# Expert-choice schedule rebalanced (five tiles chosen ahead, four in the first two-chunk run), with VectorE sharing the weight products of the fill slot

A Trainium2 kernel in raw Bass, reviewed for correctness before it was run.

## The reference

~~~python
import numpy as np
import jax
import jax.numpy as jnp
def _softmax(x, axis=-1):
    return jax.nn.softmax(x, axis=axis)
def _gelu(x):
    return jax.nn.gelu(x, approximate=True)
def _silu(x):
    return jax.nn.silu(x)
def _sigmoid(x):
    return jax.nn.sigmoid(x)
def _layernorm(x, axis=-1, eps=1e-05):
    m = jnp.mean(x, axis=axis, keepdims=True)
    v = jnp.var(x, axis=axis, keepdims=True)
    return (x - m) / jnp.sqrt(v + eps)
def _scatter_add(tgt, idx, src, axis=0):
    return tgt.at[idx].add(src)
def _segment_sum(src, seg, n):
    return jax.ops.segment_sum(src, seg, n)
kernel_name = 'mk_xattn_ffn_d1_seqx_r4_768578'
def setup_inputs(seed: int=0):
    np.random.seed(seed)
    _w = jnp.asarray
    def _rec_inputs():
        import jax
        import jax.numpy as jnp
        _rk = jax.random.key(seed)
        x = -0.0002928 + 1 * jax.random.normal(jax.random.fold_in(_rk, 1), (4, 512, 256), jnp.float32)
        _lenS = 512 - jax.random.randint(jax.random.fold_in(_rk, 7), (4,), 0, max(1, 512 // 4) + 1, jnp.int32)
        _lenS2 = 512 - jax.random.randint(jax.random.fold_in(_rk, 8), (4,), 0, max(1, 512 // 4) + 1, jnp.int32)
        _ctx_1024P = jax.random.normal(jax.random.fold_in(_rk, 11), (4, 16, 256), jnp.float32)
        _ctx_1024c = jax.random.dirichlet(jax.random.fold_in(_rk, 511), 0.3 * jnp.ones((16,), jnp.float32), (4, 512))
        _ctx_1024t = jnp.einsum('bsk,bkd->bsd', _ctx_1024c, _ctx_1024P)
        _ctx_1024t = _ctx_1024t * jax.lax.rsqrt(jnp.mean(jnp.square(_ctx_1024t)) + 1e-12) * 0.953939
        ctx_1024 = -1.39393e-06 + 0.999914 * (_ctx_1024t + 0.3 * jax.random.normal(jax.random.fold_in(_rk, 611), (4, 512, 256), jnp.float32))
        return (x, ctx_1024)
    x, ctx_1024 = _rec_inputs()
    def _L0_xattn_setup():
        import jax, jax.numpy as jnp
        import numpy as np
        H = 16
        D_MODEL = 256
        D_K = D_MODEL // H
        def _split_heads(x, B, S):
            return x.reshape(B, S, H, D_K).transpose(0, 2, 1, 3)
        key = jax.random.key(seed)
        ks = jax.random.split(key, 11)
        B, S, D = (2, 512, D_MODEL)
        sc = 1.0 / np.sqrt(D)
        return {'query': jax.random.normal(ks[0], (B, S, D), jnp.float32), 'key': jax.random.normal(ks[1], (B, S, D), jnp.float32), 'value': jax.random.normal(ks[2], (B, S, D), jnp.float32), 'Wq': jax.random.normal(ks[3], (D, D), jnp.float32) * sc, 'bq': jnp.zeros((D,), jnp.float32), 'Wk': jax.random.normal(ks[4], (D, D), jnp.float32) * sc, 'bk': jnp.zeros((D,), jnp.float32), 'Wv': jax.random.normal(ks[5], (D, D), jnp.float32) * sc, 'bv': jnp.zeros((D,), jnp.float32), 'Wo': jax.random.normal(ks[6], (D, D), jnp.float32) * sc, 'bo': jnp.zeros((D,), jnp.float32)}
    _L0_xattn_all = _L0_xattn_setup()
    _L0_xattn_in = {k: v for k, v in _L0_xattn_all.items() if k in ('Wq', 'bq', 'Wk', 'bk', 'Wv', 'bv', 'Wo', 'bo')}
    del _L0_xattn_all
    def _L0_ffn_setup():
        import jax, jax.numpy as jnp
        import numpy as np
        EPS = 1e-05
        HEADS = 8
        DIM_KEY = 128
        K = 16
        NUM_KEYS = 64
        key = jax.random.key(seed)
        ks = jax.random.split(key, 5)
        B, T, D = (1, 256, 256)
        x = jax.random.normal(ks[0], (B, T, D), dtype=jnp.float32)
        norm_w = jnp.ones((D,), dtype=jnp.float32)
        wq = jax.random.normal(ks[1], (D, DIM_KEY * HEADS * 2), dtype=jnp.float32) * 0.02
        keys = jax.random.normal(ks[2], (HEADS, NUM_KEYS, 2, DIM_KEY), dtype=jnp.float32) * 0.02
        expert_down = jax.random.normal(ks[3], (NUM_KEYS * NUM_KEYS, D), dtype=jnp.float32) * 0.02
        expert_up = jax.random.normal(ks[4], (NUM_KEYS * NUM_KEYS, D), dtype=jnp.float32) * 0.02
        return {'x': x, 'norm_w': norm_w, 'wq': wq, 'keys': keys, 'expert_down': expert_down, 'expert_up': expert_up}
    _L0_ffn_all = _L0_ffn_setup()
    _L0_ffn_in = {k: v for k, v in _L0_ffn_all.items() if k in ('norm_w', 'wq', 'keys', 'expert_down', 'expert_up')}
    del _L0_ffn_all
    return {'x': x, 'ctx_1024': ctx_1024, 'L0_xattn_Wq': _L0_xattn_in['Wq'], 'L0_xattn_bq': _L0_xattn_in['bq'], 'L0_xattn_Wk': _L0_xattn_in['Wk'], 'L0_xattn_bk': _L0_xattn_in['bk'], 'L0_xattn_Wv': _L0_xattn_in['Wv'], 'L0_xattn_bv': _L0_xattn_in['bv'], 'L0_xattn_Wo': _L0_xattn_in['Wo'], 'L0_xattn_bo': _L0_xattn_in['bo'], 'L0_ffn_norm_w': _L0_ffn_in['norm_w'], 'L0_ffn_wq': _L0_ffn_in['wq'], 'L0_ffn_keys': _L0_ffn_in['keys'], 'L0_ffn_expert_down': _L0_ffn_in['expert_down'], 'L0_ffn_expert_up': _L0_ffn_in['expert_up']}
def reference(x, ctx_1024, L0_xattn_Wq, L0_xattn_bq, L0_xattn_Wk, L0_xattn_bk, L0_xattn_Wv, L0_xattn_bv, L0_xattn_Wo, L0_xattn_bo, L0_ffn_norm_w, L0_ffn_wq, L0_ffn_keys, L0_ffn_expert_down, L0_ffn_expert_up):
    import jax
    import jax.numpy as jnp
    def _L0_xattn_ref(query, key, value, Wq, bq, Wk, bk, Wv, bv, Wo, bo):
        import jax, jax.numpy as jnp
        import numpy as np
        H = 16
        D_MODEL = 256
        D_K = D_MODEL // H
        def _split_heads(x, B, S):
            return x.reshape(B, S, H, D_K).transpose(0, 2, 1, 3)
        B, S, D = query.shape
        q = _split_heads(query @ Wq + bq, B, S)
        k = _split_heads(key @ Wk + bk, B, key.shape[1])
        v = _split_heads(value @ Wv + bv, B, value.shape[1])
        scores = jnp.einsum('bhqd,bhkd->bhqk', q, k) / jnp.sqrt(jnp.asarray(D_K, q.dtype))
        p_attn = jax.nn.softmax(scores, axis=-1)
        x = jnp.einsum('bhqk,bhkd->bhqd', p_attn, v)
        x = x.transpose(0, 2, 1, 3).reshape(B, S, H * D_K)
        return x @ Wo + bo
    def _L0_ffn_ref(x, norm_w, wq, keys, expert_down, expert_up):
        import jax, jax.numpy as jnp
        import numpy as np
        EPS = 1e-05
        HEADS = 8
        DIM_KEY = 128
        K = 16
        NUM_KEYS = 64
        B, T, D = x.shape
        inv = jax.lax.rsqrt(jnp.mean(x * x, axis=-1, keepdims=True) + EPS)
        x_norm = x * inv * norm_w
        q = (x_norm @ wq).reshape(B, T, HEADS, 2, DIM_KEY)
        sim = jnp.einsum('bthpd,hkpd->pbthk', q, keys)
        s1, i1 = jax.lax.top_k(sim[0], K)
        s2, i2 = jax.lax.top_k(sim[1], K)
        all_idx = (i1[..., :, None] * NUM_KEYS + i2[..., None, :]).reshape(B, T, HEADS, K * K)
        all_scores = (s1[..., :, None] + s2[..., None, :]).reshape(B, T, HEADS, K * K)
        final_scores, pk = jax.lax.top_k(all_scores, K)
        final_idx = jnp.take_along_axis(all_idx, pk, axis=-1)
        wd = expert_down[final_idx]
        wu = expert_up[final_idx]
        hidden = jnp.einsum('btd,bthkd->bthk', x_norm, wd)
        hidden = jax.nn.gelu(hidden, approximate=False)
        hidden = hidden * jax.nn.relu(final_scores)
        out = jnp.einsum('bthk,bthkd->btd', hidden, wu)
        return out
    x = x + _L0_xattn_ref(_layernorm(x, axis=-1), ctx_1024, ctx_1024, L0_xattn_Wq, L0_xattn_bq, L0_xattn_Wk, L0_xattn_bk, L0_xattn_Wv, L0_xattn_bv, L0_xattn_Wo, L0_xattn_bo)
    x = x + _L0_ffn_ref(_layernorm(x, axis=-1), L0_ffn_norm_w, L0_ffn_wq, L0_ffn_keys, L0_ffn_expert_down, L0_ffn_expert_up)
    return x
_drawn_inputs = setup_inputs
def setup_inputs(seed=0):
    import zlib
    import numpy as np
    out = dict(_drawn_inputs(seed))
    spreads = {'L0_xattn_bq': (0.0, 0.382),
     'L0_xattn_bk': (0.0, 0.8),
     'L0_xattn_bv': (0.0, 0.1),
     'L0_xattn_bo': (0.0, 0.1),
     'L0_ffn_norm_w': (1.0, 0.6)}
    factors = {'L0_ffn_wq': 5.106,
     'L0_ffn_keys': 5.09,
     'L0_ffn_expert_down': 5.131,
     'L0_ffn_expert_up': 5.021}
    for name, (base, spread) in spreads.items():
        noise = np.random.default_rng([zlib.crc32(name.encode()), seed]).standard_normal(out[name].shape)
        drawn = base * np.exp(spread * noise) if base else spread * noise
        out[name] = jnp.asarray(drawn.astype(out[name].dtype))
    for name, factor in factors.items():
        out[name] = (out[name] * factor).astype(out[name].dtype)
    return out
~~~

## The kernel before

This version passed the check below.

Parts that the change does not touch are left out, as marked.

~~~python
import numpy as np
import concourse.bass as bass
from concourse import mybir
from contextlib import ExitStack
F32 = mybir.dt.float32
BF16 = mybir.dt.bfloat16
I32 = mybir.dt.int32
U32 = mybir.dt.uint32
ALU = mybir.AluOpType
ACT = mybir.ActivationFunctionType
AX = mybir.AxisListType
B, S, D = 4, 512, 256
NT = B * S
P = 128
KD = D // P
H, DK = 16, 16
HG = 4
NG = B * H // HG
TB = S // P
NSLOT = 6
QPART = (0, 0, 1, 1, 0, 2)
KPART = (0, 1, 0, 1, 2, 0)
SK = NSLOT * DK
MR = 2
EPS = 1e-5
FH, NK, TOPK = 8, 64, 16
NE = NK * NK
HP = FH * 2
JL = NE // P
TILES = NT // P
CH = 2
TC = CH * P
TK = 16
BPT = P // TK
ROWS = [TOPK // (a + 1) for a in range(TOPK)]
NC = sum(ROWS)
SEGS = []
# ... lines 38 to 42 left out
GONE = float(np.float32(-3.0e38))
PBITS, LOW = 25, 6
# ... lines 45 to 53 left out
def build(nc, x, ctx_in, Wq, bq, Wk, bk, Wv, bv, Wo, bo, norm_w, wq, keys, down, up, out):
    ctx = ExitStack()
    with ctx:
        def sem(name):
            return ctx.enter_context(nc.semaphore(name))
        parts_d = nc.dram_tensor("parts_d", (B, 2, 3, D, S), BF16, kind="Internal").ap()
        mrow_d = nc.dram_tensor("mrow_d", (NG, MR * HG, S), BF16, kind="Internal").ap()
        x1_d = nc.dram_tensor("x1_d", (NT, D), F32, kind="Internal").ap()
        xn_d = nc.dram_tensor("xn_d", (P, KD, NT + P), F32, kind="Internal").ap()
        downT_d = nc.dram_tensor("downT_d", (P, KD, JL, P), F32, kind="Internal").ap()
        tok_d = nc.dram_tensor("tok_d", (TILES * P, 5 * P), BF16, kind="Internal").ap()
        WORDS = 53200
        mem = Arena(ctx.enter_context(nc.sbuf_tensor("mem", [P, WORDS], F32)), WORDS)
        psum = [ctx.enter_context(nc.psum_tensor(f"bank{i}", [P, 512], F32)) for i in range(8)]
# ... lines 68 to 128 left out
        wq_sb = [mem.take(KD * 2 * P).rearrange("p (k n) -> p k n", k=KD) for _ in range(2)]
        ky_sb = [mem.take(2 * P).rearrange("p (c d) -> p c d", c=2) for _ in range(2)]
        wqT = mem.take(2 * KD * P).rearrange("p (c k f) -> p c k f", c=2, k=KD)
        kyT = mem.take(2 * NK).rearrange("p (c n) -> p c n", c=2)
        mem.at = mark
        downT = mem.take(KD * JL * P).rearrange("p (k j e) -> p k j e", k=KD, j=JL)
        up_sb = mem.take(JL * D).rearrange("p (j d) -> p j d", j=JL)
        iota = mem.take(P * TK // 2, BF16).rearrange("p (c t) -> p c t", c=P)
        coef = [mem.take(JL * TC).rearrange("p (j t) -> p j t", j=JL) for _ in range(2)]
        xm = [mem.take(KD * TC).rearrange("p (k t) -> p k t", k=KD) for _ in range(2)]
        oh = [mem.take(P * TK // 2, BF16).rearrange("p (c t) -> p c t", c=P) for _ in range(2)]
        oj = [mem.take(JL * TK // 2, BF16).rearrange("p (c t) -> p c t", c=JL) for _ in range(2)]
        ow = [mem.take(3 * JL * TK // 2, BF16).rearrange("p (w c t) -> p w c t", w=3, c=JL) for _ in range(2)]
        gm = [mem.take(2 * TC).rearrange("p (j t) -> p j t", j=2) for _ in range(4)]
        tokT = [mem.take(5 * P // 2, BF16).rearrange("p (c t) -> p c t", c=5) for _ in range(4)]
        outT = mem.take(KD * TC).rearrange("p (k t) -> p k t", k=KD)
        xr = mem.take(CH * D).rearrange("p (t d) -> p t d", t=CH)
        SLOTS = NG + 5
        NA = 6
        TASKS = ([("search", h) for h in range(FH)] + [("candidates", 0)] + [("choose", s) for s in range(4)] +
                 [("keys", 0)] + [("extract", s) for s in range(4)])
        def spread(n_tiles, first, steps):
            n = n_tiles * len(TASKS)
            return [(first + t * (steps - first) // n, t // len(TASKS), *TASKS[t % len(TASKS)]) for t in range(n)]
        def choice_start(tile):
            return 2 * HG + 2 * tile
        choice = {}
        for _t in range(NA):
            for _s, _, _kind, _i in spread(1, 5, 32):
                choice.setdefault((choice_start(_t) + _s // 16, _s % 16), []).append((_t, _kind, _i))
        before = [(0, "xT", (0, 0)), (0, "xT", (0, 1)), (0, "cT", (0, 0)), (0, "cT", (0, 1)), (0, "proj", (0, 0)),
                  (0, "proj", (0, 1)), (0, "proj", (0, 2)), (0, "proj", (0, 3)), (0, "v", (0, 0)), (0, "v", (0, 1))]
        plan = []
        for g in range(SLOTS):
            b, r = g // HG, g % HG
            ev = []
            if 1 <= g <= NG:
# ... lines 166 to 178 left out
            if g % 2 == 0 and g >= choice_start(0):
                tile = (g - choice_start(0)) // 2
                if tile < NA:
                    ev += [(1, "sim", (tile, 0)), (2, "sim", (tile, 1))]
                if 1 <= tile <= NA:
                    ev.append((6, "tok", tile - 1))
            if g < JL // 2:
                ev.append((7, "down", g))
            if g < HP // 2:
# ... lines 188 to 192 left out
        def place(name, index):
            e = order[(name, index)]
            return e % 2, e // 2, psum[6 + e % 2]
        def wait_taken(eng, name, index):
            bank, n, _ = place(name, index)
            eng.wait_ge(misc_read[bank], n + 1)
        def wait_filled(eng, name, index):
            bank, n, ps = place(name, index)
            eng.wait_ge(misc_full[bank], n + 1)
            return ps, misc_read[bank]
        consts = sem("consts")
# ... lines 204 to 232 left out
        HBN = 8
# ... lines 234 to 239 left out
        xm_ld = [sem(f"xm_ld{i}") for i in range(2)]
        xr_ld = sem("xr_ld")
        sim_mm = sem("sim_mm")
        sim_ev = sem("sim_ev")
        dve_step = sem("dve_step")
        pool_step = sem("pool_step")
        st1 = sem("st1")
        cix = sem("cix")
        key = sem("key")
        dec_w = sem("dec_w")
        dec = sem("dec")
        wsp = sem("wsp")
        tok_mm = sem("tok_mm")
        tok_ev = sem("tok_ev")
        tok_wr = sem("tok_wr")
        tokT_ld = [sem(f"tokT_ld{i}") for i in range(4)]
        oh_rdy = sem("oh_rdy")
        ow_rdy = sem("ow_rdy")
        c_mm = sem("c_mm")
        c_ev = sem("c_ev")
        g_mm = sem("g_mm")
        g_act = sem("g_act")
        m_rdy = sem("m_rdy")
        o_mm = sem("o_mm")
        ot_ev = sem("ot_ev")
        fin_mm = sem("fin_mm")
        fin_add = sem("fin_add")
        out_wr = sem("out_wr")
        def sim_filled(eng, tile):
            if isinstance(tile, int) and tile < NA:
                if tile >= 0:
                    wait_filled(eng, "sim", (tile, 1))
            else:
                eng.wait_ge(sim_mm, tile * 2 - (2 * NA - 2))
        def sim_taken(eng, tile):
            if isinstance(tile, int) and tile < NA:
                wait_taken(eng, "sim", (tile, 0))
                wait_taken(eng, "sim", (tile, 1))
            else:
                eng.wait_ge(sim_ev, tile * 2 - (2 * NA - 2))
        def tok_filled(eng, tile):
            if isinstance(tile, int) and tile < NA:
                if tile >= 0:
                    wait_filled(eng, "tok", tile)
            else:
                eng.wait_ge(tok_mm, tile - (NA - 1))
        def at_least(eng, s, value):
            if isinstance(value, int) and value <= 0:
                return
            eng.wait_ge(s, value)
        class Steps:
            def __init__(self, eng, s):
                self.eng, self.s, self.n = eng, s, 0
            def count(self, instruction):
                instruction.then_inc(self.s, 1)
                self.n += 1
                return self.n
            def after(self, n):
                self.eng.wait_ge(self.s, n)
            def all(self):
                if self.n:
                    self.after(self.n)
            def restart(self):
                if self.n:
                    self.after(self.n)
                    self.eng.sem_clear(self.s)
                    self.n = 0
        def runs(eng, run):
            run(-1, 1, NA, 1, -1)
            run(0, 2, NA + 1, 3, 0)
            with eng.Fori(0, 2) as i:
                run(i * 2 + 2, 2, i * 3 + (NA + 4), 3, None)
            run(6, 1, TILES, 0, 6)
            run(7, 1, TILES, 0, 7)
            run(8, 1, TILES, 0, 8)
        def on(k, lo, hi):
            return k is None or lo <= k <= hi
        def walk(k0, n_slots, t0, n_tiles, kk0):
            tasks = spread(n_tiles, 0, 16 * n_slots)
            turned = t0 - 2 if kk0 in (None, 0, 6) else t0 - 1
            for x in range(16 * n_slots):
                sl = x // 16
                kk = None if kk0 is None else kk0 + sl
                par = (0 if kk0 is None else kk0) + sl
                now = {"tasks": [(t0 + t, kind, i) for s, t, kind, i in tasks if s == x],
                       "fetch": [t0 + (t + 1) for s, t, kind, i in tasks if s == x and (kind, i) == ("search", 4)],
                       "mult": [(t0 + (t + 1), x - s) for s, t, kind, i in tasks
                                if x - s in (0, 1) and (kind, i) == ("choose", 3)],
                       "turn": [t0 + t for s, t, kind, i in tasks if s + 3 == x and (kind, i) == ("extract", 3)]}
                if x == 2 and kk0 in (None, 0, 6):
                    now["turn"].insert(0, t0 - 1)
                if now["turn"]:
                    turned = now["turn"][-1]
                now["turned"] = turned
                yield x % 16, k0 + sl, par % 2, kk, now
        def back(k, par, kk, q, lag):
            q -= lag
            if q >= 0:
                return k, par, kk, q
            return k - 1, 1 - par, None if kk is None else kk - 1, q + 16
        block = ctx.enter_context(nc.Block())
        @block.sync
        def _(sp):
# ... lines 343 to 398 left out
            def load_sim_input(tile):
                if not isinstance(tile, int) or tile > 0:
                    sim_filled(sp, tile - 1)
                sp.dma_start(xs, xn_d[:, :, bass.ds(tile * P, P)]).then_inc(xs_ld, 16)
            def store_choice(tile):
                if isinstance(tile, int) and tile < NA:
                    wait_taken(sp, "tok", tile)
                else:
                    sp.wait_ge(tok_ev, tile - (NA - 1))
                sp.dma_start(tok_d[bass.ds(tile * P, P), :], tokS.rearrange("p c t -> p (c t)")).then_inc(tok_wr, 16)
            load_x(0)
# ... lines 410 to 415 left out
            for g in range(SLOTS):
# ... lines 417 to 427 left out
                if r == 3 and b >= 1:
                    store_half(b - 1, 0)
                    store_half(b - 1, 1)
                if g < JL // 2:
                    wait_taken(sp, "down", g)
                    sp.dma_start(downT_d[:, :, 2 * g:2 * g + 2, :], dT[g % 2]).then_inc(dT_wr[g % 2], 16)
                tile = (g + 1 - choice_start(0)) // 2
                if g == choice_start(tile) - 1 and 0 <= tile < NA:
                    for e in range(2):
                        sp.wait_ge(xn_wr[e], 16 * (tile // TB + 1))
                    load_sim_input(tile)
                if g == choice_start(tile) and 1 <= tile <= NA:
                    store_choice(tile - 1)
            for s in (*x1_wr, xn_wr[0]):
                sp.wait_ge(s, 16 * B)
            sp.wait_ge(xn_wr[1], 16 * (B + 1))
            for s in dT_wr:
                sp.wait_ge(s, 16 * (JL // 4))
            sp.wait_ge(tok_wr, 16 * NA)
            sp.sem_inc(phase, 1)
            sp.wait_ge(phase, 5)
            def load_choice(tile, r):
                if isinstance(tile, int):
                    at_least(sp, ow_rdy, (tile - 3) * BPT)
                sp.wait_ge(tok_wr, (tile + 1) * 16)
                sp.dma_start(tokT[r].rearrange("p c t -> p (c t)"), tok_d[bass.ds(tile * P, P), :]).then_inc(tokT_ld[r], 16)
            load_choice(0, 0)
            load_sim_input(NA)
            load_choice(1, 1)
            JQ = JL // 4
            for i in range(4):
                sp.dma_start(downT[:, :, i * JQ:(i + 1) * JQ, :], downT_d[:, :, i * JQ:(i + 1) * JQ, :]).then_inc(dt_ld[i], 16)
            for i in range(4):
                src = up.rearrange("(p j) d -> p j d", j=JL)[:, i * JQ:(i + 1) * JQ, :]
                sp.dma_start(up_sb[:, i * JQ:(i + 1) * JQ, :], src).then_inc(up_ld[i], 16)
            def run(*where):
                for q, k, par, kk, now in walk(*where):
                    if q == 0 and on(kk, 1, 8):
                        at_least(sp, out_wr, (k - 1) * 16)
                        sp.dma_start(xr, x1_d[bass.ds((k - 1) * TC, TC), :].rearrange("(t p) d -> p t d", p=P))\
                          .then_inc(xr_ld, 16)
                    if q == 2 and on(kk, -1, 6):
                        at_least(sp, g_mm, k * 16)
                        sp.dma_start(xm[1 - par], xn_d[:, :, bass.ds((k + 1) * TC, TC)]).then_inc(xm_ld[1 - par], 16)
                    for tile in now["turn"]:
                        store_choice(tile)
                    for tile in now["fetch"]:
                        load_sim_input(tile)
                    if q == 6 and on(kk, 1, 8):
                        sp.wait_ge(fin_add, k)
                        dst = out.rearrange("b s d -> (b s) d")[bass.ds((k - 1) * TC, TC), :]
                        sp.dma_start(dst.rearrange("(t p) d -> p t d", p=P), xr).then_inc(out_wr, 16)
                    if q == 6 and on(kk, 0, 6):
                        load_choice(k * 2 + 3, 3 if par == 0 else 1)
                    if q == 15 and on(kk, -1, 5):
                        load_choice(k * 2 + 4, 0 if par == 0 else 2)
            runs(sp, run)
            sp.wait_ge(out_wr, 8 * 16)
        @block.gpsimd
        def _(pool):
# ... lines 488 to 506 left out
            def candidate_numbers(u):
                at_least(pool, st1, (u + 1) * FH)
                at_least(pool, key, u)
                if isinstance(u, int) and u == 0:
                    pool.wait_ge(pcd, 1)
                steps.all()
                ii = i16
                n0 = steps.count(nc.gpsimd.tensor_tensor(i64, ii[:, :, 0, :], k64.unsqueeze(2).to_broadcast([P, FH, TOPK]),
                                                         ALU.mult))
                steps.after(n0)
                for a, rows, n, at in SEGS:
# ... lines 518 to 537 left out
            def first_rstd(b):
                pool.wait_ge(ln_stat, 8 * (b + 1))
                nc.gpsimd.tensor_scalar(rstd[0], mv[:, :, 1], EPS, None, ALU.add).then_inc(ln_rstd, 1)
                pool.wait_ge(ln_rstd, 2 * b + 1)
                nc.gpsimd.tensor_tensor(rstd[1], rstd[0], half, ALU.pow).then_inc(ln_rstd, 1)
            def split_projection(b, n):
# ... lines 544 to 546 left out
                if b or n >= 2:
                    pool.wait_ge(part_wr[(n + 2) % 4], 16 * (b if n < 2 else b + 1))
                nc.gpsimd.tensor_copy(c[:, 0, :], f).then_inc(split, 1)
                pool.wait_ge(split, 4 * e + 1)
# ... lines 551 to 555 left out
            def second_scale(n):
# ... lines 557 to 559 left out
                if n:
                    pool.wait_ge(e_out, 2 * n)
                nc.gpsimd.tensor_scalar(a, mve[:, :, 1], EPS, None, ALU.add).then_inc(e_scale, 1)
                pool.wait_ge(e_scale, base + 1)
                nc.gpsimd.tensor_tensor(r, a, half[:, 0:CH], ALU.pow).then_inc(e_scale, 1)
                pool.wait_ge(e_scale, base + 2)
                nc.gpsimd.tensor_tensor(v1, mve[:, :, 1], r, ALU.mult).then_inc(e_scale, 1)
                pool.wait_ge(e_scale, base + 3)
                nc.gpsimd.tensor_tensor(v2, v1, r, ALU.mult).then_inc(e_scale, 1)
                pool.wait_ge(e_scale, base + 4)
                nc.gpsimd.tensor_scalar(v3, v2, EPS, None, ALU.add).then_inc(e_scale, 1)
                pool.wait_ge(e_scale, base + 5)
                nc.gpsimd.tensor_tensor(v2, v3, half[:, 0:CH], ALU.pow).then_inc(e_scale, 1)
                pool.wait_ge(e_scale, base + 6)
                nc.gpsimd.tensor_tensor(s2, v2, r, ALU.mult).then_inc(e_fin, 1)
            first_rstd(0)
            for n in range(4):
                split_projection(0, n)
            for g in range(SLOTS):
                b, r = g // HG, g % HG
                tile = (g - choice_start(0)) // 2
                ends = g == choice_start(tile) + 1 and 0 <= tile < NA
                if r == 0 and b + 1 < B:
                    first_rstd(b + 1)
# ... lines 584 to 596 left out
            pool.wait_ge(phase, 5)
            numbers = coef[0].rearrange("p j t -> p (j t)")[:, 0:P * TK].bitcast(I32).rearrange("p (c t) -> p c t", c=P)
            nc.gpsimd.iota(numbers, pattern=[[1, P], [0, TK]], base=0, channel_multiplier=0).then_inc(iconst, 1)
            pool.wait_ge(iconst, 1)
            nc.gpsimd.tensor_copy(iota, numbers).then_inc(iconst, 1)
            def weigh(c, par, q):
                pool.wait_ge(oh_rdy, c * 2 + 2)
                at_least(pool, c_mm, c - 1)
                i0 = oj[q % 2].unsqueeze(1).to_broadcast([P, 3, JL, TK])
                t0 = q % BPT * TK
                i1 = tokT[2 * (1 - par) + q // BPT][:, 2:5, t0:t0 + TK].unsqueeze(2).to_broadcast([P, 3, JL, TK])
                nc.gpsimd.tensor_tensor(ow[q % 2], i0, i1, ALU.mult).then_inc(ow_rdy, 1)
            def run(*where):
                steps.restart()
                for q, k, par, kk, now in walk(*where):
                    for tile, kind, i in now["tasks"]:
                        if kind == "candidates":
                            candidate_numbers(tile)
                    if on(kk, -1, 6):
                        weigh((k + 1) * 16 + q, par, q)
                    for tile, kind, i in now["tasks"]:
                        if (kind, i) == ("extract", 3):
                            weight_parts(tile)
            runs(pool, run)
        @block.scalar
        def _(act):
            act.wait_ge(w_ld, 12 * 16)
            def take(name, index):
                if name in ("o", "oT"):
                    return
                ps, done = wait_filled(act, name, index)
                if name in ("xT", "cT"):
                    b, e = index
                    dst = xT if name == "xT" else cT
                    src = ps[:, :].rearrange("p (k t) -> p k t", k=KD)
                    nc.scalar.copy(dst[:, :, e * TC:(e + 1) * TC], src).then_inc(done, 1)
                elif name == "proj":
                    b, n = index
                    if b or n >= 2:
                        act.wait_ge(split, 4 * (4 * b + n - 1))
                    nc.scalar.activation(proj[n % 2], ps[:, :], ACT.Identity, bias=bqk[:, n % 2, n // 2:n // 2 + 1])\
                      .then_inc(done, 1)
                elif name == "v":
                    b, e = index
                    if b >= 2:
# ... lines 642 to 647 left out
                    i.then_inc(done, 1)
                elif name == "max":
                    if index >= 2:
                        act.wait_ge(mr_wr[index % 2], 16 * (index // 2))
                    nc.scalar.copy(mrow[index % 2][0:MR * HG, :], ps[0:MR * HG, 0:S // 2].bitcast(BF16)).then_inc(done, 1)
                elif name == "aT":
                    b, e = index
                    src = ps[:, :].rearrange("p (k t) -> p k t", k=KD)
                    nc.scalar.copy(aT[:, :, e * TC:(e + 1) * TC], src).then_inc(done, 1)
                elif name == "yT":
                    b, e = index
                    if b >= 1:
# ... lines 660 to 663 left out
                    i.then_inc(done, 1)
                elif name == "down":
                    src = ps[:, :].rearrange("p (k j e) -> p k j e", k=KD, j=2)
                    if index >= 2:
                        act.wait_ge(dT_wr[index % 2], 16 * (index // 2))
                    nc.scalar.copy(dT[index % 2], src).then_inc(done, 1)
                elif name == "sim":
                    tile, n = index
                    if tile and n == 0:
                        act.wait_ge(st1, FH * tile)
                    nc.scalar.copy(sim[:, n * 512:(n + 1) * 512], ps[:, :]).then_inc(done, 1)
                elif name == "tok":
                    if index:
                        act.wait_ge(tok_wr, 16 * index)
                    nc.scalar.copy(tokS, ps[:, 0:5 * P // 2].bitcast(BF16).rearrange("p (c t) -> p c t", c=5))\
                      .then_inc(done, 1)
                elif name == "wqT":
                    if index >= 1:
                        wait_taken(act, "wqk", index - 1)
# ... lines 683 to 715 left out
            def take_sim(tile, n):
                act.wait_ge(sim_mm, tile * 2 - (2 * NA - 1 - n))
                if n == 0:
                    at_least(act, st1, tile * FH)
# ... lines 720 to 730 left out
            def take_coef(k, par, q):
# ... lines 732 to 734 left out
                src = psum[2 + q % 2][:, :].rearrange("p (t j) -> p j t", j=JL)
                nc.scalar.copy(coef[1 - par][:, :, q * TK:(q + 1) * TK], src).then_inc(c_ev, 1)
            def take_out(k):
                act.wait_ge(o_mm, k * 16)
# ... lines 739 to 742 left out
            take_sim(NA, 1)
            def run(*where):
                for q, k, par, kk, now in walk(*where):
                    if on(kk, 0, 7):
# ... lines 747 to 758 left out
        def _(dve):
# ... lines 760 to 769 left out
            def first_norm_apply(b):
# ... lines 771 to 774 left out
                for t in range(TB):
                    nc.vector.tensor_scalar(xn_sb[:, t, :], x_sb[b % 3][:, t, :], mv[:, t, 0:1], rstd[1][:, t:t + 1],
                                            ALU.subtract, ALU.mult).then_inc(ln_out, 1)
            def max_parts(g):
                m, n = mpart[g % 2], nmx[g % 2]
# ... lines 780 to 815 left out
            def second_norm(b, e):
# ... lines 817 to 821 left out
                for t in range(CH):
                    nc.vector.tensor_scalar(y_sb[e][:, t, :], x1[e][:, t, :], mve[:, t, 0:1], chain[5][:, t:t + 1],
                                            ALU.subtract, ALU.mult).then_inc(e_out, 1)
            dve.wait_ge(econst, 4)
            nc.vector.tensor_scalar(pcode, pcode, PBITS, None, ALU.logical_shift_left).then_inc(pcd, 1)
            def bits(ap):
                return ap.bitcast(I32)
# ... lines 829 to 902 left out
            def decode(v):
                a = bits(kA.rearrange("p h n -> p (h n)"))
                b = bits(kB.rearrange("p h n -> p (h n)"))
                at_least(dve, wsp, v)
                tok_filled(dve, v - 1)
                steps.all()
# ... lines 909 to 912 left out
                eh = steps.count(nc.vector.tensor_scalar(eH, b, NE - 1, 5, ALU.bitwise_and, ALU.logical_shift_right))
                el = steps.count(nc.vector.tensor_scalar(eL, b, JL - 1, None, ALU.bitwise_and))
                steps.after(wb)
                nc.vector.tensor_tensor(bits(wf), wA, wB, ALU.bitwise_or).then_inc(dec_w, 1)
# ... lines 917 to 919 left out
            def choose_experts(tile, kind, i):
                if kind == "search":
                    search(tile, i)
                elif kind == "candidates":
                    candidates()
                elif kind == "choose":
                    choose(i)
                elif kind == "keys":
                    make_keys(tile)
                else:
                    extract(i)
                    if i == 3:
# ... lines 932 to 950 left out
                    if r == 2 and b >= 1 and i in (12, 14):
                        residual(b - 1, (i - 12) // 2)
                    if r == 2 and b >= 1 and i in (13, 15):
                        second_norm(b - 1, (i - 13) // 2)
                    for tile, kind, n in choice.get((g, i), []):
                        if (kind, n) == ("search", 0):
                            steps.restart()
                        choose_experts(tile, kind, n)
            dve.wait_ge(e_out, 4 * B)
            dve.sem_inc(phase, 1)
            dve.wait_ge(phase, 5)
            def one_hots(k, par, kk, q):
                c, r = (k + 1) * 16 + q, 2 * (1 - par) + q // BPT
                if kk == -1 and q == 0:
                    dve.wait_ge(iconst, 2)
                if q % BPT == 0:
                    dve.wait_ge(tokT_ld[r], ((k + 1) * 2 + q // BPT) * 4 + (16 - 4 * r))
                at_least(dve, c_mm, c - 1)
                at_least(dve, ow_rdy, c - 1)
                t0 = q % BPT * TK
                tt = tokT[r]
                nc.vector.tensor_tensor(oj[q % 2], tt[:, 1:2, t0:t0 + TK].to_broadcast([P, JL, TK]), iota[:, 0:JL, :],
                                        ALU.is_equal).then_inc(oh_rdy, 1)
                nc.vector.tensor_tensor(oh[q % 2], tt[:, 0:1, t0:t0 + TK].to_broadcast([P, P, TK]), iota,
                                        ALU.is_equal).then_inc(oh_rdy, 1)
            def weigh_hidden(k, par, q):
                dve.wait_ge(g_act, k * 16 + (q + 1))
                if q == 0:
                    dve.wait_ge(c_ev, (k + 1) * 16)
                nc.vector.tensor_tensor(gm[q % 4], gm[q % 4], coef[par][:, 2 * q:2 * q + 2, :], ALU.mult)\
                  .then_inc(m_rdy, 1)
            def add_residual(k):
                dve.wait_ge(fin_mm, k)
                dve.wait_ge(xr_ld, k * 16)
                nc.vector.tensor_tensor(xr, psum[1][:, :].rearrange("p (t d) -> p t d", t=CH), xr, ALU.add)\
                  .then_inc(fin_add, 1)
            def run(*where):
                steps.restart()
                for q, k, par, kk, now in walk(*where):
                    k1, p1, kk1, q1 = back(k, par, kk, q, 1)
                    if on(kk1, 0, 7):
                        weigh_hidden(k1, p1, q1)
                    if on(kk, -1, 6):
                        one_hots(k, par, kk, q)
                    for task in now["tasks"]:
                        choose_experts(*task)
                    if q == 4 and on(kk, 1, 8):
                        add_residual(k)
            runs(dve, run)
        @block.tensor
        def _(pe):
# ... lines 1002 to 1005 left out
            def event(name, index):
# ... lines 1007 to 1009 left out
                if name in ("xT", "cT"):
                    b, e = index
                    if name == "xT":
                        pe.wait_ge(ln_out, 4 * (b + 1))
                    else:
                        pe.wait_ge(c_ld[b % 2], 16 * (b // 2 + 1))
                    src = xn_sb if name == "xT" else c_sb[b % 2]
                    for k in range(KD):
                        for t in range(CH):
                            last = turn(ps[:, k * TC + t * P:k * TC + (t + 1) * P],
                                        src[:, e * CH + t, k * P:(k + 1) * P], identf)
                elif name == "proj":
                    b, n4 = index
                    wait_taken(pe, "cT" if n4 % 2 else "xT", (b, 0))
                    wait_taken(pe, "cT" if n4 % 2 else "xT", (b, 1))
                    w, src = (Wk_sb, cT) if n4 % 2 else (Wq_sb, xT)
                    for k in range(KD):
                        last = mm(ps[:, :], w[:, k, n4 // 2 * P:(n4 // 2 + 1) * P], src[:, k, :], k == 0, k == KD - 1)
                elif name == "v":
                    b, e = index
                    wait_taken(pe, "cT", (b, e))
                    for t in range(CH):
# ... lines 1032 to 1034 left out
                        last = mm(o, ones[0:1, :], brow[0:1, 0:D], False, True)
                elif name == "max":
                    g = index
                    pe.wait_ge(mp_done, 3 * (g + 1))
                    psb = ps[:, 0:S // 2].bitcast(BF16)
                    for t in range(TB):
                        last = turn(psb[0:MR * HG, t * P:(t + 1) * P], mpart[g % 2][:, t].rearrange("p c h -> p (c h)"), identb)
                elif name == "oT":
                    g = index
                    pe.wait_ge(o_ev, g + 1)
# ... lines 1045 to 1155 left out
            def similarities(tile, n):
                if n == 0:
                    pe.wait_ge(xs_ld, tile * 16 + 16)
                at_least(pe, sim_ev, tile * 2 + (n - 2 * NA))
                for k in range(KD):
                    last = mm(psum[0][:, :], xs[:, k, :], wqk[:, k, n * 512:(n + 1) * 512], k == 0, k == KD - 1)
                last.then_inc(sim_mm, 1)
            def turn_numbers(tile, k, q):
                pe.wait_ge(dec, tile + 1)
                pe.wait_ge(wsp, tile + 1)
                at_least(pe, tok_ev, tile - NA)
                at_least(pe, fin_add, k - 1 if q <= 3 else k)
                psb = psum[1][:, 0:5 * P // 2].bitcast(BF16)
                for c in range(5):
                    last = turn(psb[:, c * P:(c + 1) * P], tok[:, c, :], identb)
                last.then_inc(tok_mm, 1)
            def coefficients(k, q):
                c = (k + 1) * 16 + q
                pe.wait_ge(oh_rdy, c * 2 + 2)
                pe.wait_ge(ow_rdy, c + 1)
                at_least(pe, c_ev, c - 1)
                for t in range(TK):
                    for w in range(3):
                        last = mm(psum[2 + q % 2][:, t * JL:(t + 1) * JL], oh[q % 2][:, :, t], ow[q % 2][:, w, :, t],
                                  w == 0, w == 2)
                last.then_inc(c_mm, 1)
            def hidden(k, kk, par, q):
                if kk == 0 and q % 4 == 0:
                    pe.wait_ge(dt_ld[q // 4], 16)
                if q == 0:
                    pe.wait_ge(xm_ld[par], (k - par) * 8 + 16)
                at_least(pe, g_act, k * 16 + (q - 1))
                for j in range(2):
                    for c in range(KD):
                        last = mm(psum[4 + q % 2][:, j * TC:(j + 1) * TC], downT[:, c, 2 * q + j, :], xm[par][:, c, :],
                                  c == 0, c == KD - 1)
                last.then_inc(g_mm, 1)
            def output(k, kk, q):
                if kk == 0 and q % 4 == 0:
                    pe.wait_ge(up_ld[q // 4], 16)
                if q == 0:
                    at_least(pe, ot_ev, k)
                pe.wait_ge(m_rdy, k * 16 + (q + 1))
                for j in range(2):
# ... lines 1200 to 1203 left out
            def turn_output(k, turned):
                pe.wait_ge(ot_ev, k)
                at_least(pe, tok_ev, turned - (NA - 1))
                at_least(pe, fin_add, k - 1)
                for t in range(CH):
                    for c in range(KD):
                        last = turn(psum[1][:, t * D + c * P:t * D + (c + 1) * P], outT[:, c, t * P:(t + 1) * P], identf)
                last.then_inc(fin_mm, 1)
            similarities(NA, 0)
            similarities(NA, 1)
            def run(*where):
                for q, k, par, kk, now in walk(*where):
                    if on(kk, 0, 7):
                        hidden(k, kk, par, q)
                    k1, p1, kk1, q1 = back(k, par, kk, q, 1)
                    if on(kk1, -1, 6):
                        coefficients(k1, q1)
                    k2, p2, kk2, q2 = back(k, par, kk, q, 2)
                    if on(kk2, 0, 7):
                        output(k2, kk2, q2)
                    for tile in now["turn"]:
                        turn_numbers(tile, k, q)
                    if q == 3 and on(kk, 1, 8):
                        turn_output(k, now["turned"])
                    for tile, n in now["mult"]:
                        similarities(tile, n)
            runs(pe, run)
_INS = ["x", "ctx_1024", "L0_xattn_Wq", "L0_xattn_bq", "L0_xattn_Wk", "L0_xattn_bk", "L0_xattn_Wv", "L0_xattn_bv",
        "L0_xattn_Wo", "L0_xattn_bo", "L0_ffn_norm_w", "L0_ffn_wq", "L0_ffn_keys", "L0_ffn_expert_down",
        "L0_ffn_expert_up"]
def kernel(**inputs):
# ... lines 1235 to 1238 left out
    for name in _INS:
        a = np.ascontiguousarray(inputs[name])
        arrays[f"in_{name}"] = a
        args.append(nc.dram_tensor(f"in_{name}", a.shape, mybir.dt.from_np(a.dtype), kind="ExternalInput").ap())
    out = nc.dram_tensor("out_0", (B, S, D), F32, kind="ExternalOutput").ap()
# ... lines 1244 to 1247 left out
~~~

## The change

The change moves one tile of expert choice out of the attention phase (`NA = 5`) and into the FFN pipeline, where the run over chunks 0 and 1 now chooses four tiles instead of three. In the fill slot, where VectorE has little to do, it takes every third weight product (`OWN` = blocks 2, 5, 8, 11, 14) off GPSIMD and counts those on a new semaphore `ow_own`. `block_weighed` translates "block c is weighed" into the right semaphore and count for every consumer. The aim is a shorter attention phase and a faster pipeline fill.

~~~diff
--- before.py
+++ after.py
@@ -143,9 +143,9 @@
         tokT = [mem.take(5 * P // 2, BF16).rearrange("p (c t) -> p c t", c=5) for _ in range(4)]
         outT = mem.take(KD * TC).rearrange("p (k t) -> p k t", k=KD)
         xr = mem.take(CH * D).rearrange("p (t d) -> p t d", t=CH)
         SLOTS = NG + 5
-        NA = 6
+        NA = 5
         TASKS = ([("search", h) for h in range(FH)] + [("candidates", 0)] + [("choose", s) for s in range(4)] +
                  [("keys", 0)] + [("extract", s) for s in range(4)])
         def spread(n_tiles, first, steps):
             n = n_tiles * len(TASKS)
@@ -254,8 +254,9 @@
         tok_wr = sem("tok_wr")
         tokT_ld = [sem(f"tokT_ld{i}") for i in range(4)]
         oh_rdy = sem("oh_rdy")
         ow_rdy = sem("ow_rdy")
+        ow_own = sem("ow_own")
         c_mm = sem("c_mm")
         c_ev = sem("c_ev")
         g_mm = sem("g_mm")
         g_act = sem("g_act")
@@ -282,8 +283,17 @@
                 if tile >= 0:
                     wait_filled(eng, "tok", tile)
             else:
                 eng.wait_ge(tok_mm, tile - (NA - 1))
+        OWN = [q for q in range(16) if q % 3 == 2]
+        def block_weighed(eng, c):
+            if isinstance(c, int) and c in OWN:
+                eng.wait_ge(ow_own, OWN.index(c) + 1)
+            elif isinstance(c, int) and c < 16:
+                if c >= 0:
+                    eng.wait_ge(ow_rdy, c + 1 - sum(o < c for o in OWN))
+            else:
+                eng.wait_ge(ow_rdy, c + (1 - len(OWN)))
         def at_least(eng, s, value):
             if isinstance(value, int) and value <= 0:
                 return
             eng.wait_ge(s, value)
@@ -305,11 +315,11 @@
                     self.eng.sem_clear(self.s)
                     self.n = 0
         def runs(eng, run):
             run(-1, 1, NA, 1, -1)
-            run(0, 2, NA + 1, 3, 0)
+            run(0, 2, NA + 1, 4, 0)
             with eng.Fori(0, 2) as i:
-                run(i * 2 + 2, 2, i * 3 + (NA + 4), 3, None)
+                run(i * 2 + 2, 2, i * 3 + (NA + 5), 3, None)
             run(6, 1, TILES, 0, 6)
             run(7, 1, TILES, 0, 7)
             run(8, 1, TILES, 0, 8)
         def on(k, lo, hi):
@@ -447,9 +457,10 @@
             sp.sem_inc(phase, 1)
             sp.wait_ge(phase, 5)
             def load_choice(tile, r):
                 if isinstance(tile, int):
-                    at_least(sp, ow_rdy, (tile - 3) * BPT)
+                    block_weighed(sp, (tile - 3) * BPT - 1)
+                    block_weighed(sp, (tile - 3) * BPT - 2)
                 sp.wait_ge(tok_wr, (tile + 1) * 16)
                 sp.dma_start(tokT[r].rearrange("p c t -> p (c t)"), tok_d[bass.ds(tile * P, P), :]).then_inc(tokT_ld[r], 16)
             load_choice(0, 0)
             load_sim_input(NA)
@@ -611,9 +622,9 @@
                 for q, k, par, kk, now in walk(*where):
                     for tile, kind, i in now["tasks"]:
                         if kind == "candidates":
                             candidate_numbers(tile)
-                    if on(kk, -1, 6):
+                    if on(kk, -1, 6) and not (kk == -1 and q in OWN):
                         weigh((k + 1) * 16 + q, par, q)
                     for tile, kind, i in now["tasks"]:
                         if (kind, i) == ("extract", 3):
                             weight_parts(tile)
@@ -965,15 +976,20 @@
                     dve.wait_ge(iconst, 2)
                 if q % BPT == 0:
                     dve.wait_ge(tokT_ld[r], ((k + 1) * 2 + q // BPT) * 4 + (16 - 4 * r))
                 at_least(dve, c_mm, c - 1)
-                at_least(dve, ow_rdy, c - 1)
+                block_weighed(dve, c - 2)
                 t0 = q % BPT * TK
                 tt = tokT[r]
                 nc.vector.tensor_tensor(oj[q % 2], tt[:, 1:2, t0:t0 + TK].to_broadcast([P, JL, TK]), iota[:, 0:JL, :],
                                         ALU.is_equal).then_inc(oh_rdy, 1)
                 nc.vector.tensor_tensor(oh[q % 2], tt[:, 0:1, t0:t0 + TK].to_broadcast([P, P, TK]), iota,
                                         ALU.is_equal).then_inc(oh_rdy, 1)
+                if kk == -1 and q in OWN:
+                    dve.wait_ge(oh_rdy, c * 2 + 1)
+                    i0 = oj[q % 2].unsqueeze(1).to_broadcast([P, 3, JL, TK])
+                    i1 = tt[:, 2:5, t0:t0 + TK].unsqueeze(2).to_broadcast([P, 3, JL, TK])
+                    nc.vector.tensor_tensor(ow[q % 2], i0, i1, ALU.mult).then_inc(ow_own, 1)
             def weigh_hidden(k, par, q):
                 dve.wait_ge(g_act, k * 16 + (q + 1))
                 if q == 0:
                     dve.wait_ge(c_ev, (k + 1) * 16)
@@ -1171,9 +1187,9 @@
                 last.then_inc(tok_mm, 1)
             def coefficients(k, q):
                 c = (k + 1) * 16 + q
                 pe.wait_ge(oh_rdy, c * 2 + 2)
-                pe.wait_ge(ow_rdy, c + 1)
+                block_weighed(pe, c)
                 at_least(pe, c_ev, c - 1)
                 for t in range(TK):
                     for w in range(3):
                         last = mm(psum[2 + q % 2][:, t * JL:(t + 1) * JL], oh[q % 2][:, :, t], ow[q % 2][:, w, :, t],
~~~

## The check

The check is the build for the chip, then a run in the instruction-level simulator with its race detector on. The run must end, and the outputs must be finite and agree with the reference within bounds. The ways it can end:

A. it passes
B. a data race: two accesses to the same memory (SBUF, PSUM or DRAM) that nothing orders, a PSUM bank conflict among them
C. a semaphore race: a wait that different increments can meet, or an increment or clear that is not ordered with a wait and can change what the wait sees
D. deadlock or hang: instructions wait on each other for ever, whether the build finds the cycle, the simulator stops, or the run times out
E. NaN or inf turns up in an output or on the way
F. wrong values: finite, but they differ from the reference by more than the check allows
G. a read of memory that was never written or still holds another tile's data, or an access out of bounds
H. the build refuses the kernel: no space, an operand or instruction that the hardware rules do not allow, or a check of the builder such as low-precision accumulation
I. the chip stops the program with an error

## The review, before the run

**Tile cover.** The runs choose tile 5, then 6–9, then 10–12 and 13–15 in the `Fori`. With five chosen ahead that makes 16. `sim_mm`, `sim_ev`, `tok_mm` and `tok_ev` are all offset by `NA`, and the first loop tile gets thresholds 1 and 2. Phase-1 `sim` and `tok` events end with `tok` 4 at g=18, where `store_choice(4)` also stands. Safe.

**Weight blocks.**
- GPSIMD does 11 of the first 16 blocks. `c + 1 - sum(o < c for o in OWN)` gives 1,2,3,4,5,6,7,8,9,10,11 for c=0,1,3,4,6,7,9,10,12,13,15. From 16 on, `c + (1 - len(OWN))` starts at 12. Correct.
- `ow[q % 2]`: VectorE writes after `c_mm >= c-1`, as GPSIMD does. PE reads after `block_weighed(pe, c)`. Safe.
- `oj[q % 2]`: the same-engine read follows `dve.wait_ge(oh_rdy, c * 2 + 1)`. Reuse waits for block c-2. Safe.
- `tokT`: tile 4 waits `ow_rdy` 6. GPSIMD's block 7 follows VectorE's `one_hots(7)`, which waited `ow_own` 2, so blocks 2 and 5 are covered. Tile 5 waits `ow_rdy` 11 and `ow_own` 5; tile 6 waits 19. Safe.
- The VectorE product uses the same three-free-dimension bf16 patterns as GPSIMD, with all operands at partition 0. Its 0/1 factor makes the result exact.

**Denser run.** Four tiles in 32 steps take 8 steps each. Last extracts fall at x=7, 15, 23, 31 and turns at 10, 18, 26, then 2 of the next run. At x=19, `turned` is 7 and `tok_ev >= 3` is right. PSUM bank 1 stays ordered by `fin_add` and `tok_ev`. Fetch at 8t+1, similarities at 8t+5 and 8t+6, and search at 8t+8 keep a workable order. `load_choice(5)` to `load_choice(9)` all follow their stores.

**Step counters: the least trusted place.** Both VectorE's and GPSIMD's `run` begin with `steps.restart()`. It emits `self.after(self.n)`, then `sem_clear`, then sets the Python count to zero. `self.n` is a build-time number. The body of `with eng.Fori(0, 2) as i:` is built once, as its register-valued `tile` and `k` and the `isinstance(..., int)` tests show. The restart at the head of the body therefore carries one fixed threshold: the count left by `run(0, 2, NA + 1, 4, 0)`.

Let one tile make X counted steps on an engine. `candidate_numbers` on GPSIMD and `decode` on VectorE both call `steps.count`, so X > 0 on each.
- Trip 0: the semaphore holds 4X from the preceding run. The wait for 4X passes and the semaphore is cleared. The body then counts three tiles, reaching 3X.
- Trip 1: the same instruction waits for 4X. The semaphore holds 3X, and only this engine's later instructions could raise it. It never passes.

Before the change the preceding run and the body each had three tiles, so one threshold suited both trips. Nothing in the diff restores that equality. The visible task code does not restart per tile: phase 1 does so in the caller, at `("search", 0)`, and the loop runs do not. VectorE and GPSIMD both stop at the head of the second trip. PE, ScalarE and SP then starve on `oh_rdy`, `m_rdy` and `fin_add`. The `run(6, ...)` restart, built with 3X, would have been right but is never reached.

**What could come first.** Slot -1, run 0 and trip 0 show no unordered access or ambiguous wait. No new SBUF space is taken and only one semaphore is added. Numerics are unchanged.

Chances: A 5%, B 2%, C 3%, D 87%, E 0.5%, F 1%, G 0.5%, H 1%, I 0%.

Forecast: D.

## The result

The version deadlocked.

~~~text
DeadlockException: Deadlock detected!
simulate(): machine quiescent with 5 timeline(s) still parked — deadlock:
  core 0 I-14527: parked on SemWait { wait: SyncWait { sync_type: semaphore, id: 184, ant_name: Some("oh_rdy"), wait_mode: sem_ge_reg, wait_value: None, wait_reg: Some("PE_tmp_14523") }, receive_overhead_ns: 12 }
  core 0 I-1505: parked on SemWait { wait: SyncWait { sync_type: semaphore, id: 170, ant_name: Some("pool_step"), wait_mode: sem_ge_imm, wait_value: Some(44), wait_reg: None }, receive_overhead_ns: 8 }
  core 0 I-18002: parked on SemWait { wait: SyncWait { sync_type: semaphore, id: 178, ant_name: Some("tok_ev"), wait_mode: sem_ge_reg, wait_value: None, wait_reg: Some("SP_tmp_650") }, receive_overhead_ns: 0 }
  core 0 I-3181: parked on SemWait { wait: SyncWait { sync_type: semaphore, id: 187, ant_name: Some("c_mm"), wait_mode: sem_ge_reg, wait_value: None, wait_reg: Some("Activation_tmp_3178") }, receive_overhead_ns: 4 }
  core 0 I-7863: parked on SemWait { wait: SyncWait { sync_type: semaphore, id: 169, ant_name: Some("dve_step"), wait_mode: sem_ge_imm, wait_value: Some(676), wait_reg: None }, receive_overhead_ns: 11 }
  Core 0: DVE waits for an instruction of its own.
  The program has branches, so an instruction said to be still to come may never run.
  Core 0: DVE is stuck at I-7863 (ISA, kernel.py:315): dve_step (Sem169) is 507 and must be >= 676. DVE I-7904 (Max, kernel.py:848) adds 1 on each pass of its loop, and DVE is stuck in that loop at I-7863; 506 more instructions would add to it.
  Core 0: PL is stuck at I-1505 (ISA, kernel.py:315): pool_step (Sem170) is 33 and must be >= 44. PL I-1558 (TensorTensor, kernel.py:525) adds 1 on each pass of its loop, and PL is stuck in that loop at I-1505; 32 more instructions would add to it.
  Core 0: PE is stuck at I-14527 (RegisterAlu, just before kernel.py:1019): oh_rdy (Sem184) is 160 and must be >= 162. DVE I-7891 (TensorTensor, kernel.py:983) adds 1 on each pass of its loop, and DVE is stuck in that loop at I-7863; 95 more instructions would add to it.
  Core 0: SP is stuck at I-18002 (FusedRegOps, just before kernel.py:418): tok_ev (Sem178) is 7 and must be >= 8. ACT I-3207 (TensorCopy, kernel.py:735) adds 1 on each pass of its loop, and ACT is stuck in that loop at I-3181; 3 more instructions would add to it.
  Core 0: ACT is stuck at I-3181 (EventSemaphore, just before kernel.py:747): c_mm (Sem187) is 80 and must be >= 81. PE I-14500 (Matmult, kernel.py:1019) adds 1 on each pass of its loop, and PE is stuck in that loop at I-14527; 48 more instructions would add to it.
~~~

## The repair

A later version passed the same check. Against the failing version:

~~~diff
--- before.py
+++ after.py
@@ -612,28 +612,29 @@
             nc.gpsimd.tensor_copy(iota, numbers).then_inc(iconst, 1)
             def weigh(c, par, q):
                 pool.wait_ge(oh_rdy, c * 2 + 2)
                 at_least(pool, c_mm, c - 1)
                 i0 = oj[q % 2].unsqueeze(1).to_broadcast([P, 3, JL, TK])
                 t0 = q % BPT * TK
                 i1 = tokT[2 * (1 - par) + q // BPT][:, 2:5, t0:t0 + TK].unsqueeze(2).to_broadcast([P, 3, JL, TK])
                 nc.gpsimd.tensor_tensor(ow[q % 2], i0, i1, ALU.mult).then_inc(ow_rdy, 1)
             def run(*where):
-                steps.restart()
                 for q, k, par, kk, now in walk(*where):
                     for tile, kind, i in now["tasks"]:
                         if kind == "candidates":
                             candidate_numbers(tile)
                     if on(kk, -1, 6) and not (kk == -1 and q in OWN):
                         weigh((k + 1) * 16 + q, par, q)
                     for tile, kind, i in now["tasks"]:
                         if (kind, i) == ("extract", 3):
                             weight_parts(tile)
+                steps.restart()
+            steps.restart()
             runs(pool, run)
         @block.scalar
         def _(act):
             act.wait_ge(w_ld, 12 * 16)
             def take(name, index):
                 if name in ("o", "oT"):
                     return
                 ps, done = wait_filled(act, name, index)
                 if name in ("xT", "cT"):
@@ -995,29 +996,30 @@
                     dve.wait_ge(c_ev, (k + 1) * 16)
                 nc.vector.tensor_tensor(gm[q % 4], gm[q % 4], coef[par][:, 2 * q:2 * q + 2, :], ALU.mult)\
                   .then_inc(m_rdy, 1)
             def add_residual(k):
                 dve.wait_ge(fin_mm, k)
                 dve.wait_ge(xr_ld, k * 16)
                 nc.vector.tensor_tensor(xr, psum[1][:, :].rearrange("p (t d) -> p t d", t=CH), xr, ALU.add)\
                   .then_inc(fin_add, 1)
             def run(*where):
-                steps.restart()
                 for q, k, par, kk, now in walk(*where):
                     k1, p1, kk1, q1 = back(k, par, kk, q, 1)
                     if on(kk1, 0, 7):
                         weigh_hidden(k1, p1, q1)
                     if on(kk, -1, 6):
                         one_hots(k, par, kk, q)
                     for task in now["tasks"]:
                         choose_experts(*task)
                     if q == 4 and on(kk, 1, 8):
                         add_residual(k)
+                steps.restart()
+            steps.restart()
             runs(dve, run)
         @block.tensor
         def _(pe):
             def mm(o, l, r, first=True, last=True):
                 return nc.tensor.matmul(o, l, r, start=first, stop=last)
             def turn(o, i, ident):
                 return nc.tensor.transpose(o, i, ident)
             def event(name, index):
                 bank, n, ps = place(name, index)
~~~

## Which parts matter

Each of these was run through the same check:

- the repair without its part at lines 621 to 621 (from `steps.restart()`) of the failing version: passed the check
- the repair without its part at lines 1004 to 1004 (from `steps.restart()`) of the failing version: passed the check
- only the part of the repair at lines 1004 to 1004 (from `steps.restart()`) of the failing version: failed with a data race ("RaceCondition: Single-core race (core 0) / READ(mem) without proper synchronization with prior op WRITE(mem) which is DVE instruction #3030, but this READ is only synchronized with DVE instructions through #3022. / Prior Instruction I-7898 : DVE Max out=[dt.float32@mem_set+3520:[[53200, 128], [1, 8]]] in=[dt.float32@mem_set+2496:[[53200, 128], [1, 64]]]  update:S[dve_step]++1")
- the repair without its part at lines 631 to 631 (from `runs(pool, run)`) of the failing version: failed with a data race ("RaceCondition: Single-core race (core 0) / READ(mem) without proper synchronization with prior op WRITE(mem) which is Pool instruction #399, but this READ is only synchronized with Pool instructions through #397. / Prior Instruction I-1555 :  PL TensorTensor wait:S[pool_step]>=66 out=[dt.int32@mem_set+4032:[[53200, 128], [1, 128]]] in=[dt.int32@mem_set+3776:[[53200, 128], [32, 8], [1, 16]], dt.int32@mem_set+4176:[[53200, 128], [0, 8], [0, 16]]] op=AluOpType.mult  update:S[pool_step]++1")
- the repair without its part at lines 1015 to 1015 (from `runs(dve, run)`) of the failing version: failed with a data race ("RaceCondition: Single-core race (core 0) / READ(mem) without proper synchronization with prior op WRITE(mem) which is DVE instruction #3030, but this READ is only synchronized with DVE instructions through #3022. / Prior Instruction I-7898 : DVE Max out=[dt.float32@mem_set+3520:[[53200, 128], [1, 8]]] in=[dt.float32@mem_set+2496:[[53200, 128], [1, 64]]]  update:S[dve_step]++1")
- only the part of the repair at lines 621 to 621 (from `steps.restart()`) of the failing version: deadlocked, as before

## Why

**The fault.** `steps.restart()` stands at the head of `run` on VectorE and on GPSIMD. It emits `self.after(self.n)` and `self.eng.sem_clear(self.s)`, then sets `self.n` to zero. `self.n` is a Python count, fixed when the code is built. The body of `with eng.Fori(0, 2) as i:` is built once, so its head wait carries the count left by the run built before it.

The change made that run `run(0, 2, NA + 1, 4, 0)`, with four tiles, and left the loop body at three. In the version before, both had three, so one threshold suited both trips.

**The arithmetic.**
- VectorE: 676 = 4 × 169, and the semaphore stands at 507 = 3 × 169.
- GPSIMD: 44 = 4 × 11, and the semaphore stands at 33 = 3 × 11.
- Trip 0: the wait meets four tiles' worth, passes, and the clear follows. The body then counts three tiles.
- Trip 1: the same wait asks for four tiles' worth and finds three.

The other counts place the stop at trip 1. `oh_rdy` rises by 2 per block, so 160 means 80 blocks, c = 0 to 79. With `c = (k + 1) * 16 + q`, that is every chunk through k = 3, the end of trip 0. PE asks for 162, which is block 80, the first of k = 4.

**Who waits for whom.** On each engine the wait comes first in the loop body, and the instructions that would raise the count stand after it in the same stream. The tool says so: "DVE waits for an instruction of its own." The same holds for GPSIMD on `pool_step`.

The other three engines only follow:
- PE waits for VectorE's `oh_rdy`.
- ScalarE waits for `c_mm` 81, which PE would give.
- SP waits for `tok_ev` 8. With `tile - (NA - 1)` that is tile 12, whose turn comes at x = 2 of trip 1.

**The repair.** It moves `steps.restart()` to the end of `run` and adds one before `runs`. The tail wait in the loop body then asks for what that same body has just counted, three tiles on each trip, and clears afterwards. Every run and every trip starts from zero. This is a cure: the waits stay and their thresholds become attainable.

**What the runs of parts decide.**
- Deleting the head calls (lines 621 and 1004) is not essential; leaving out either deletion still passed. With the added calls in place `self.n` is zero at each head, so `if self.n:` emits nothing.
- The added calls (at 631 and 1015) are needed once the head call is gone. Without either one, the check reports a data race. With no restart in the loop body, the second trip's fixed thresholds are already met by the first trip's counts, so those waits do not order that trip's own instructions.
- Deleting only the VectorE head call also races. Deleting only the GPSIMD head call deadlocks as before, since VectorE's head wait is still there.

The new block accounting (`OWN`, `block_weighed`, `ow_own`) has nothing to do with the fault: the repair leaves it alone and passes.

**Not settled.** No run separates the `steps.restart()` before `runs` from the tail call. No run keeps both head calls beside the added ones; by the code that should pass (not run). The per-tile counts 169 and 11 are inferred from the totals. The race reports as printed do not name the reading instruction or the trip.

## On a chip

The fault would hang a chip too: a sequencer waits on a semaphore that only its own later instructions raise, so the wait is never met. This rests on the code and on the Trainium skill's page "Debugging Trainium Hangs", which lists unsatisfiable semaphore waits among the causes of kernel hangs; the run on a chip was not made.

## The review in hindsight

The review was right in letter, cause and place. The deciding step was to treat `self.n` as a build-time number and the `Fori` body as built once, then compare the count left by the run before the loop with the count one trip makes: "the same instruction waits for 4X. The semaphore holds 3X". The tool's 676 against 507 and 44 against 33 are exactly 4X against 3X on the two engines, and `oh_rdy` at 160 confirms the head of the second trip.

It also explained why the earlier version passed, since both runs then had three tiles. It closed the new weight-block accounting with numbers, and the passing repair leaves that accounting unchanged.

One small point was loose. The review had PE, ScalarE and SP starve "on `oh_rdy`, `m_rdy` and `fin_add`". PE did stop on `oh_rdy`, but ScalarE was parked on `c_mm` and SP on `tok_ev`. All of these follow from the same stop, so the forecast does not depend on it.

## What to carry to other kernels

When a wait inside a hardware loop takes its threshold from a build-time counter, check the number on the first trip and again on the second: with a wait and clear at the head of the body, the code before the loop and one pass of the body must leave the same count. A change to the amount of work before such a loop can break it with no edit to the loop's own synchronisation. Waiting and clearing at the end of the body, on what that body itself counted, removes this dependence, provided the count is also zero when the loop is entered. Deleting VectorE's reset without replacing it turned the hang into a data race here.
